# A change to a kernel

A Trainium2 kernel in raw Bass. Each change is traced through the code before it is run; then its result is given, and at the end why.

## The inputs

The reference program's inputs, by name, type and shape:

~~~text
x: float32 [16, 256, 256]
ctx_1024: float32 [16, 256, 256]
L0_xattn_igate_kernel: float32 [768, 8]
L0_xattn_igate_bias: float32 [8]
L0_xattn_fgate_kernel: float32 [768, 8]
L0_xattn_fgate_bias: float32 [8]
L0_xattn_outnorm_weight: float32 [8, 32]
L0_ffn_w12: float32 [8, 1024, 256]
L0_ffn_w3: float32 [8, 256, 512]
L0_ffn_gate_w: float32 [8, 256]
~~~

## The kernel

This version passes the check below. Parts that the changes do not touch are left out, as marked.

~~~python
from contextlib import ExitStack
import numpy as np
import concourse.bass as bass
from concourse import mybir
ALU = mybir.AluOpType
ACT = mybir.ActivationFunctionType
AX = mybir.AxisListType
F32 = mybir.dt.float32
F32R = mybir.dt.float32r
BF16 = mybir.dt.bfloat16
F16 = mybir.dt.float16
I32 = mybir.dt.int32
U32 = mybir.dt.uint32
P = 128
B, S, E = 16, 256, 256
NH, DH = 8, 32
NE, HID = 8, 512
TOPK = 2
NC = S // P
NK = E // P
HG = P // DH
NG = NH // HG
DV = DH + 1
WIDE = 3
N = B * S
NT = N // P
TILES = (N * TOPK + NE * (P - 1)) // P
LANES = TILES + TILES % 2
ROWS = N + 2 * P
ROW = E + NE
KH = HID // P
NX = 4
NI = 8
TURNS = 2
KS = float(DH) ** -0.5
LN_EPS, HEAD_EPS, NORM_EPS = 1e-5, 1e-6, 1e-6
PARTS = 3
# ... lines 38 to 43 stand in the diff
AHEAD = slice(P - LEAD * NH, P)
REST = slice(0, P - LEAD * NH)
PIECES = NE * NK * 2
KEPT = PIECES - B
def wait(eng, sem, value):
    if isinstance(value, int) and value <= 0:
        return
    eng.wait_ge(sem, value)
class Steps:
    def __init__(self, eng, sem, base):
        self.eng, self.sem, self.base, self.n = eng, sem, base, 0
    def then(self, ins):
# ... lines 56 to 62 stand in the diff
    table = nc.dram_tensor("token_table", (ROWS, ROW), F32).ap()
    x_t = x.rearrange("(b c p) e -> b p c e", c=NC, p=P)
    ctx_t = ctx.rearrange("(b c p) e -> b p c e", c=NC, p=P)
# ... lines 66 to 72 stand in the diff
        def sem(name):
            return stack.enter_context(nc.semaphore(name))
        weighs = stack.enter_context(nc.psum_tensor("weighs", [P, 2, 512], F32))
# ... lines 76 to 78 left out
        w12h = sb("w12h", [P, NE, NK, 2 * HID], F32R)
        w12l = sb("w12l", [P, NE, NK, 2 * HID], F32R)
# ... lines 81 to 84 left out
        scores = sb("scores", [P, NT, NE])
        etab = sb("etab", [P, TILES], I32)
        clear = sb("clear", [P, TILES], I32)
        index = sb("index", [P, TILES], U32)
# ... lines 89 to 91 left out
        onwb = sb("onwb", [P, NH, DH], on=early)
# ... lines 93 to 102 left out
        def kept(flat_, b):
            return flat_[:, bass.ds((b + KEPT) * HID, HID)].bitcast(F32).rearrange("p (k s) -> p k s", k=NK)
# ... lines 105 to 113 left out
        zrow = sb("zrow", [P, ROW], on=a)
# ... lines 115 to 123 left out
        KN = [sb(f"kn{i}", [P, E], on=m) for i in range(2)]
        AUG = [sb(f"aug{i}", [P, NC, NH, DV], on=m) for i in range(2)]
        VW = [sb(f"vw{i}", [P, NH, DV], on=m) for i in range(2)]
# ... lines 127 to 133 stand in the diff
        st3 = sb("st3", [P, NC, 6], on=m)
        mv3 = sb("mv3", [P, NC, 2], on=m)
        lnv3 = sb("lnv3", [P, NC], on=m)
        rs3 = sb("rs3", [P, NC], on=m)
        nb3 = sb("nb3", [P, NC], on=m)
        m.close()
        a.close()
# ... lines 141 to 170 stand in the diff
        HD = [sb(f"hd{i}", [P, HID], on=f) for i in range(2)]
        HTH = [sb(f"hth{i}", [P, KH, P], F32R, on=f) for i in range(2)]
        HTL = [sb(f"htl{i}", [P, KH, P], F32R, on=f) for i in range(2)]
        W3H = [sb(f"w3h{i}", [P, KH * E], F32R, on=f) for i in range(2)]
        W3L = [sb(f"w3l{i}", [P, KH * E], F32R, on=f) for i in range(2)]
        MINUS = [t[:, n * HID:(n + 1) * HID] for t in W3H + W3L for n in range(2)]
        YS = [sb(f"ys{i}", [P, E], on=f) for i in range(2)]
        PC = [sb(f"pc{i}", [P, 1], on=f) for i in range(NX)]
        f.close()
        def sems(*names):
# ... lines 181 to 187 stand in the diff
        ln1_steps, ln1_log, ln1_rstd, q_ready, eps_set = sems(
            "ln1_steps", "ln1_log", "ln1_rstd", "q_ready", "eps_set")
        qT_psum, qT_ready, gates_psum, gates_ready, gc_ready = sems(
            "qT_psum", "qT_ready", "gates_psum", "gates_ready", "gc_ready")
        pair_in, pair_dve, pair_act, m_parts, g_parts, g_there, g_rest, parts_out = sems(
            "pair_in", "pair_dve", "pair_act", "m_parts", "g_parts", "g_there", "g_rest", "parts_out")
        abs_ready, log_ready, g_ready, dcol_ready, cols_psum, cols_ready, fm_ready = sems(
            "abs_ready", "log_ready", "g_ready", "dcol_ready", "cols_psum", "cols_ready", "fm_ready")
        wst_in, raw_in, added = two("wst_in"), two("raw_in"), two("added")
        late_in = sems(*(f"late_in_{n}" for n in range(KEPT // 2)))
        w_hi, w_lo, dcol_zero, minus_hi, late_lo = sems("w_hi", "w_lo", "dcol_zero", "minus_hi", "late_lo")
        minus_ready = sem("minus_ready")
        in3, inv3, inx, x_out, row_out = two("in3"), two("inv3"), two("inx"), two("x_out"), two("row_out")
        zeroed, late_consts, y_done, tail_steps = sems("zeroed", "late_consts", "y_done", "tail_steps")
        e_ready, d_ready, s_ready, c_ready = sems("e_ready", "d_ready", "s_ready", "c_ready")
        vw_ready, kv_psum, kvb_ready, pv_group, inter_ready = sems(
            "vw_ready", "kv_psum", "kvb_ready", "pv_group", "inter_ready")
        o0_taken, o1_taken, post_steps, cen_ready, sq_ready = sems(
            "o0_taken", "o1_taken", "post_steps", "cen_ready", "sq_ready")
        z_ready, z_log, nb_ready, sc_ready, mix_steps, x2_ready = sems(
            "z_ready", "z_log", "nb_ready", "sc_ready", "mix_steps", "x2_ready")
        late_steps, var3_log, rstd3, x2n_ready = sems("late_steps", "var3_log", "rstd3", "x2n_ready")
        x2t_psum, x2t_ready, score_psum, score_ready = sems(
            "x2t_psum", "x2t_ready", "score_psum", "score_ready")
        w3_in = two("w3_in")
        r_steps, r_diff, r_exp, r_ones, r_counts, probs_ready, probs_out = sems(
            "r_steps", "r_diff", "r_exp", "r_ones", "r_counts", "probs_ready", "probs_out")
        hots_ready, inverted, tables, codes_in = sems("hots_ready", "inverted", "tables", "codes_in")
# ... lines 216 to 222 stand in the diff
            "ht_psum", "hth_ready", "htl_ready", "y_psum", "ys_ready", "pc_ready")
        w3h_ready, w3l_ready = sems("w3h_ready", "w3l_ready")
# ... lines 225 to 232 left out
        def has(b, back):
            return not isinstance(b, int) or 0 <= b - back < B
        def expert_tiles(eng, step):
            for j in range(NX):
                step(j, j)
            with eng.Fori(1, TILES // NX) as it:
                for x in range(NX):
                    step(it * NX + x, x)
            for x in range(NX):
                step(TILES // NX * NX + x, x)
        def stages(j):
            if not isinstance(j, int):
                return True, True, True
            return j < TILES, j + 1 < TILES, j >= 1
# ... lines 247 to 254 left out
        def three_parts(eng, ops, src, rows_, counter, base_, lo, hi):
            for q in range(lo, hi):
                from_ = src[rows_, :] if q == 0 else rest[rows_, 0, q - 1, :]
                ops.tensor_copy(parts[rows_, 0, q, :], from_).then_inc(counter, 1)
# ... lines 259 to 265 left out
        def _(sp):
            sp.dma_start(X1[0], x_t[0]).then_inc(x1_in[0], 16)
            sp.dma_start(id_f[:], ident).then_inc(consts_in, 16)
            for dst, src in ((gq, gkq), (gk, gkk), (gv, gkv)):
                sp.dma_start(dst[:], src.rearrange("p (k g) -> p k g", k=NK)).then_inc(consts_in, 16)
            sp.dma_start(X1[1], x_t[1]).then_inc(x1_in[1], 16)
            def later_constants():
                for dst, src in ((ib, ibias), (fb, fbias), (io, iota)):
                    sp.dma_start(dst[:], src).then_inc(late_consts, 16)
                sp.dma_start(gate_w[:], gateT.rearrange("p (k g) -> p k g", k=NK)).then_inc(late_consts, 16)
                sp.dma_start(tri[:], trib.rearrange("p (a q) -> p a q", a=2)).then_inc(late_consts, 16)
                sp.dma_start(onwb[:], onw.rearrange("p (h d) -> p h d", h=NH)).then_inc(late_consts, 16)
                sp.wait_ge(zero_rows, 1)
                for at in (N, N + P):
                    sp.dma_start(table[at:at + P, :], zrow[:]).then_inc(zero_out, 16)
                    sp.dma_start(out[at:at + P, :], zrow[:, 0:E]).then_inc(zero_out, 16)
# ... lines 282 to 301 left out
            def load_gates(b, i):
# ... lines 303 to 305 left out
                sp.dma_start(RM[i][0:PARTS, :, :],
                             negM_dram[:, bass.ds(b * NH, NH), :]).then_inc(in3[i], 16)
# ... lines 308 to 331 left out
            def step(b, i):
                o = 1 - i
                if has(b, 0) and not (isinstance(b, int) and b < 2):
# ... lines 335 to 337 left out
                if has(b, 2):
                    sp.wait_ge(s_ready, 2 * NG * (b - 1))
                    sp.dma_start(kept(flat_l, b - 2).rearrange("p k s -> p (k s)"),
                                 w12T[:, bass.ds((b - 2 + KEPT) * HID, HID)]).then_inc(raw_in[i], 16)
                if has(b, 2):
                    wait(sp, x_out[i], 8 * (b - 2 - i))
                    sp.dma_start(X[i][:].rearrange("p c h d -> p c (h d)"), x_t[b - 2]).then_inc(inx[i], 16)
                if has(b, 0) and not (isinstance(b, int) and b < 2):
                    sp.wait_ge(pv_group, NC * (b - 1))
                    load_values(b, i)
                if isinstance(b, int) and b == LEAD - 2:
                    pair_rows(1)
                if isinstance(b, int) and b == LEAD - 1:
                    sp.wait_ge(parts_out, 32 * (1 + PARTS))
                    sp.wait_ge(zero_out, 64)
            def load_late(n):
                at = (KEPT // 2 + n) * HID
                sp.dma_start(room(flat_l, KEPT // 2 + n, HID), w12T[:, at:at + HID]).then_inc(late_in[n], 16)
            for b in range(B + 3):
                step(b, b % 2)
                if b in (B, B + 1):
                    for n in range(4 * (b - B), 4 * (b - B) + 4):
# ... lines 360 to 372 stand in the diff
                sp.dma_start(W3[i][:], w3T[:, bass.ds(e * (KH * E), KH * E)]).then_inc(w3_in[i], 16)
            def order(j, o):
                at = sp.value_load(clear[0:1, bass.ds(j, 1)], min_val=16, max_val=16 * TILES)
                sp.wait_ge(y_added[1 - o], at)
                sp.sem_inc(may_add, 1)
            sp.wait_ge(etab_ready, 1)
            for i in range(2):
# ... lines 380 to 385 stand in the diff
                if j == 0:
                    sp.sem_inc(may_add, 1)
# ... lines 388 to 392 left out
            with sp.Fori(2, (TILES - 2) // 2) as it:
# ... lines 394 to 396 left out
            for j in range((TILES - 2) // 2 * 2, TILES):
                if j + 2 < TILES:
# ... lines 399 to 401 left out
        def _(act):
# ... lines 403 to 406 left out
            def high(piece, src, count, arrived):
                act.wait_ge(arrived, count)
                nc.scalar.copy(flat_h[:, bass.ds(piece * HID, HID)], src).then_inc(w_hi, 1)
            def stage1(b, x):
# ... lines 411 to 414 left out
                if has(b, 1):
                    a_ = b - 1
                    act.wait_ge(qT_psum, a_ + 1)
                    nc.scalar.copy(kept(flat_h, a_).rearrange("p k s -> p (k s)"), bank[o][:]).then_inc(qT_ready, 1)
                if has(b, 2):
# ... lines 420 to 422 left out
                    nc.scalar.copy(GS1[i][:], bank[2 + i][0:2 * NH, 0:S]).then_inc(gates_ready, 1)
# ... lines 424 to 438 left out
            def gate_parts(part, lo, hi):
                rows_ = (AHEAD, REST)[part]
                for q in range(lo, hi):
                    act.wait_ge(g_rest, PARTS * part + q + 1)
                    src = g[rows_, :] if q == 0 else rest[rows_, 1, q - 1, :]
                    nc.scalar.copy(parts[rows_, 1, q, :], src).then_inc(g_parts, 1)
            def decays(part):
# ... lines 446 to 449 left out
                nc.scalar.activation(dcol[rows_, 1, :], negM[rows_, P:S], ACT.Exp, bias=M[rows_, P - 1:P])
                nc.scalar.activation(dcol[rows_, 2:4, :].rearrange("p a s -> p (a s)"), mx[rows_, :], ACT.Exp,
# ... lines 452 to 457 stand in the diff
                    act.wait_ge(late_consts, 16 * N_LATE)
                    forget(0)
# ... lines 460 to 473 left out
            def step(b, i):
                o = 1 - i
                if has(b, 1):
                    act.wait_ge(pv_group, NC * (b - 1) + 1)
                    wait(act, x2_ready, b - 2)
                    nc.scalar.copy(TOT[o][:, 0:NH, :].rearrange("p h d -> p (h d)"),
                                   bank[4][:, 0:NH * DV]).then_inc(o0_taken, 1)
                if has(b, 0):
                    act.wait_ge(kv_psum, b + 1)
                    wait(act, inter_ready, b - 1)
                    for j in range(HG):
                        lo, hi = j * DH, (j + 1) * DH
                        kv = bank[6][lo:hi, 0:NG * HG * DV].rearrange("p (n j d) -> p n j d", n=NG, j=HG)
                        nc.scalar.mul(KVB[i][lo:hi, :, j, :], kv[:, :, j, :], KS).then_inc(kvb_ready, 1)
                if has(b, 3):
                    act.wait_ge(x2t_psum, b - 2)
                    wait(act, score_psum, b - 3)
                    nc.scalar.copy(X2T[:].rearrange("p k s -> p (k s)"), bank[7][:]).then_inc(x2t_ready, 1)
                if has(b, 0):
                    weights(b, 1)
                if isinstance(b, int) and b == 0:
                    forget(1)
                if has(b, 1):
# ... lines 497 to 504 stand in the diff
                if has(b + 1, 0):
                    weights(b + 1, 0)
# ... lines 507 to 509 left out
                    act.wait_ge(z_log, b)
                    wait(act, y_done, b - 1)
                    nc.scalar.activation(sc[:], lnz[:], ACT.Exp, scale=-0.5).then_inc(sc_ready, 1)
# ... lines 513 to 519 stand in the diff
                    gate_parts(1, 0, 2)
                    decays(1)
                    gate_parts(1, 2, 3)
# ... lines 523 to 531 left out
                if has(b, 2):
                    act.wait_ge(x2n_ready, b - 1)
                    act.dma_start(out_t[b - 2], X[i][:].rearrange("p c h d -> p c (h d)")).then_inc(x_out[i], 16)
                    act.dma_start(table_t[b - 2], X2N[i][:]).then_inc(row_out[i], 16)
# ... lines 536 to 543 left out
            nc.scalar.activation(ex[:], first[:], ACT.Exp).then_inc(r_exp, 1)
            def expert(j, x):
                i, o = x % 2, 1 - x % 2
                up, ahead, down = stages(j)
                if up:
                    act.wait_ge(up_ready, 2 * j + 1)
                    wait(act, hd_ready, j - 1)
                    nc.scalar.activation(SG[i][:], bank[2 * i][:], ACT.Silu).then_inc(sg_ready, 1)
                if down:
                    act.wait_ge(ht_psum, j)
                    wait(act, y_psum, j - 2)
                    nc.scalar.copy(HTH[o][:].rearrange("p k s -> p (k s)"), bank[5][:]).then_inc(hth_ready, 1)
                if ahead:
                    act.wait_ge(xt_psum, j + 2)
                    wait(act, up_ready, 2 * j)
                    nc.scalar.copy(XH[o][:].rearrange("p k s -> p (k s)"), bank[4][:, 0:E]).then_inc(xh_ready, 1)
                if up:
# ... lines 561 to 580 stand in the diff
            v = nc.vector
            v.memset(zeros, 0.0).then_inc(pair_dve, 1)
# ... lines 583 to 588 stand in the diff
            def statistics(counter, b, rows_, st_, mv_):
                for c in range(NC):
                    v.bn_stats(st_[:, c, :], rows_[:, c]).then_inc(counter, 1)
# ... lines 592 to 595 left out
            def stage1(b, x):
# ... lines 597 to 599 left out
                if has(b, 1):
# ... lines 601 to 603 left out
                    for c in range(NC):
                        ins = v.tensor_scalar(Q1[o][:, c, :], X1[y][:, c, :], mv1[y][:, c, 0:1],
                                              rs1[y][:, c:c + 1], ALU.subtract, ALU.mult)
# ... lines 607 to 623 left out
            def maxima(part):
# ... lines 625 to 629 left out
                v.tensor_tensor(mx[rows_, :], cs[rows_, :], M[rows_, :], ALU.add).then_inc(g_ready, 1)
                assert st.n == K2, st.n
            def columns(part, from_):
# ... lines 633 to 637 left out
                v.tensor_scalar(cols[:, 2:4, lo:hi], at[:, 2:4], NORM_EPS, LARGEST,
                                ALU.add, ALU.min).then_inc(cols_ready, 1)
# ... lines 640 to 653 left out
            def te(t):
                return t[:].rearrange("p (t e) -> p t e", e=NE)
# ... lines 656 to 674 left out
            def step(b, i):
                pb, lb, o = b - 1, b - 2, 1 - i
# ... lines 677 to 680 left out
                def combine(c):
                    for r_ in range(2):
# ... lines 683 to 686 left out
                        v.scalar_tensor_tensor(C[:, r_, :], dots[:, r_, :], KS, D[:, r_, :],
                                               ALU.mult, ALU.mult).then_inc(c_ready, 1)
                if isinstance(b, int) and b == B + 1:
# ... lines 690 to 698 left out
                    v.tensor_tensor(rows_, rows_, last_vals, ALU.add).then_inc(x2_ready, 1)
                if post:
                    dve.wait_ge(inter_ready, b)
                    dve.wait_ge(pv_group, NC * b)
                    wait(dve, x2_ready, pb - 1)
# ... lines 704 to 706 left out
                    v.tensor_tensor(tot_[:, NH:, :], tot_[:, NH:, :],
                                    bank[5][:, 0:NH * DV].rearrange("p (h d) -> p h d", h=NH),
                                    ALU.add).then_inc(o1_taken, 1)
                if has(b, 0):
                    combine(0)
                if isinstance(b, int) and b == 2:
                    columns(1, bank[7])
                if post:
                    dve.wait_ge(o1_taken, b)
                    dve.wait_ge(o0_taken, b)
                    sums = tot_[:, :, DH]
                    v.scalar_tensor_tensor(wabs[:], sums, -1.0, sums, ALU.mult, ALU.max)
                    st.then(v.tensor_reduce(mu[:], vals, AX.X, ALU.add))
                    v.scalar_tensor_tensor(wden[:].rearrange("p (c h) -> p c h", c=NC),
                                           wabs[:].rearrange("p (c h) -> p c h", c=NC), NORM_EPS,
                                           cols[:, 2:4, bass.ds(pb * NH, NH)], ALU.add, ALU.max)
                    st.then(v.scalar_tensor_tensor(vals, heads(mu), -1.0 / DH, vals, ALU.mult, ALU.add))
                    dve.sem_inc(cen_ready, 1)
                    st.then(v.scalar_tensor_tensor(least[:], wden[:], HEAD_EPS, wden[:], ALU.mult, ALU.mult))
                if late:
                    dve.wait_ge(x2_ready, lb + 1)
                    statistics(late_steps, lb, X[i][:].rearrange("p c h d -> p c (h d)"), st3, mv3)
                if has(b, 0):
                    combine(1)
                if isinstance(b, int) and b == 0:
                    preactivation(1)
# ... lines 733 to 739 stand in the diff
                    dve.wait_ge(rstd3, lb + 1)
                    v.scalar_tensor_tensor(nb3[:], mv3[:, :, 0], -1.0, rs3[:], ALU.mult, ALU.mult).then_inc(nb_ready, 1)
                if isinstance(b, int) and b == 1:
                    three_parts(dve, v, negM, REST, m_parts, 2 * PARTS - 1, 0, PARTS)
                if isinstance(b, int) and b == B + 2:
# ... lines 745 to 747 left out
                if has(b, 3):
                    dve.wait_ge(score_psum, b - 2)
                    v.tensor_copy(scores[:, bass.ds((b - 3) * NC, NC), :],
                                  bank[6][:, NH * DV:NH * DV + NC * NE].rearrange("p (c e) -> p c e", c=NC)
# ... lines 752 to 754 left out
            def over_all(t):
                return t[:].unsqueeze(2).broadcast_to([P, NT, NE])
            def probabilities():
                dve.wait_ge(r_exp, 1)
# ... lines 759 to 767 stand in the diff
            def tile_turns():
                dve.wait_ge(past_psum, 1)
                dve.wait_ge(etab_ready, 1)
                st.then(v.tensor_copy(count[0:1, :], bank[3][0:1, 0:TILES]))
                st.then(v.tensor_tensor(turns[0:1, 1:], count[0:1, 1:], count[0:1, 0:TILES - 1], ALU.not_equal))
                st.then(v.memset(clear[0:1, 0:1], 16))
                dve.wait_ge(slot_consts, 32)
                v.scalar_tensor_tensor(clear[0:1, 1:], turns[0:1, 1:], 16.0, floor16[0:1, 1:],
                                       ALU.mult, ALU.add).then_inc(clear_ready, 1)
            v.memset(zer[:], 0.0)
            dve.wait_ge(score_ready, B)
            top2(EARLY, NT)
            v.tensor_tensor(abf[:], oh1[:], oh2[:], ALU.add).then_inc(r_ones, 1)
            v.tensor_tensor(first[:], m2[:], m1[:], ALU.subtract).then_inc(r_diff, 1)
            dve.wait_ge(r_counts, 1)
            rank = bank[0][:, 0:SCN]
            tot = bank[0][:, SCN:2 * SCN]
            for e in range(NE):
                ins = v.tensor_tensor_scan(te(cum)[:, :, e], tot.rearrange("p (t e) -> p t e", e=NE)[:, :, e], zer[:],
                                           0.0, ALU.add, ALU.add)
            st.then(ins)
            st.then(v.tensor_scalar(nei[:], te(cum)[:, NT - 1, :], float(P - 1), None, ALU.add))
            st.then(v.tensor_scalar(neb[:], nei[:], 7, None, ALU.arith_shift_right))
            st.then(v.tensor_copy(nef[:], neb[:]))
            st.then(v.memset(base[:, 0:1], 0.0))
            st.then(v.tensor_tensor_scan(base[:, 1:], nef[:], zer[:, 0:NE], 0.0, ALU.add, ALU.add))
            st.then(v.tensor_tensor(slotS[:], cum[:], tot, ALU.subtract))
# ... lines 795 to 822 stand in the diff
            token = bank[1][:, 0:TILES]
            st.then(v.scalar_tensor_tensor(fil[:], token, 0.0, spare[:], ALU.is_equal, ALU.mult))
# ... lines 825 to 830 stand in the diff
                v.tensor_tensor(XL[i][:].rearrange("p k s -> p (k s)"), bank[4][:, 0:E],
                                XH[i][:].bitcast(F32).rearrange("p k s -> p (k s)"),
                                ALU.subtract).then_inc(xl_ready, 1)
            def expert(j, x):
                i, o = x % 2, 1 - x % 2
                up, ahead, down = stages(j)
                if down:
                    dve.wait_ge(hth_ready, j)
                    wait(dve, y_psum, j - 2)
                    v.tensor_tensor(HTL[o][:].rearrange("p k s -> p (k s)"), bank[5][:],
                                    HTH[o][:].bitcast(F32).rearrange("p k s -> p (k s)"),
                                    ALU.subtract).then_inc(htl_ready, 1)
                if up:
                    dve.wait_ge(sg_ready, j + 1)
                    dve.wait_ge(up_ready, 2 * (j + 1))
                    wait(dve, ht_psum, j - 1)
                    v.tensor_tensor(HD[i][:], SG[i][:], bank[2 * i + 1][:], ALU.mult).then_inc(hd_ready, 1)
                if ahead:
                    low(j + 1, 1 - i)
                if down:
                    dve.wait_ge(y_psum, j)
                    dve.wait_ge(pc_ready, j)
                    wait(dve, y_added[o], 8 * (j - 1 - o))
                    v.tensor_scalar(YS[o][:], bank[6][:, 0:E], PC[(x - 1) % NX][:, 0:1], None, ALU.mult).then_inc(ys_ready, 1)
                if up:
                    dve.wait_ge(w3h_ready, j + 1)
                    wait(dve, y_psum, j - 1)
                    v.tensor_tensor(W3L[i][:], W3[i][:], W3H[i][:].bitcast(F32), ALU.subtract).then_inc(w3l_ready, 1)
# ... lines 859 to 862 left out
        def _(pool):
# ... lines 864 to 868 left out
            def load_w(piece, i, count):
                wait(pool, w_lo, count)
                pool.sem_inc(pool_carrier, 1)
                q.dma_start(wst[i][:], w12T[:, bass.ds(piece * HID, HID)]).then_inc(wst_in[i], 16)
# ... lines 873 to 905 left out
            def weighted(b, i):
                pool.wait_ge(inv3[i], loaded(b, i, LOADSV))
                wait(pool, kv_psum, b - 1)
                q.tensor_tensor(VW[i][:], AUG[i][:, 0],
                                cols[:, 0, bass.ds(b * NH, NH)].unsqueeze(2).broadcast_to([P, NH, DV]),
                                ALU.mult).then_inc(vw_ready, 1)
            def step(b, i):
                pb, o = b - 2, 1 - i
                if has(b, 2) and not (isinstance(b, int) and b == B + 1):
                    parts_ = [TOT[i][:, c * NH:(c + 1) * NH, 0:DH] for c in range(NC)]
                    pool.wait_ge(sc_ready, pb + 1)
                    for c in range(NC):
                        ins = q.tensor_tensor(parts_[c], parts_[c], sc[:, c * NH:(c + 1) * NH].unsqueeze(2)
                                              .broadcast_to([P, NH, DH]), ALU.mult).then_inc(mix_steps, 1)
                    for c in range(NC):
                        pool.wait_ge(mix_steps, 2 * NC * pb + c + 1)
                        if c == NC - 1:
                            pool.sem_inc(y_done, 1)
                        q.tensor_tensor(parts_[c], parts_[c], onwb[:], ALU.mult).then_inc(mix_steps, 1)
                    pool.wait_ge(inx[i], 8 * (pb - i) + 16)
                    for c in range(NC):
                        pool.wait_ge(mix_steps, 2 * NC * pb + NC + c + 1)
                        ins = q.tensor_tensor(X[i][:, c], X[i][:, c], parts_[c], ALU.add)
                    ins.then_inc(x2_ready, 1)
                if has(b, 3):
                    pool.wait_ge(minus_ready, b - 2)
                    q.dma_start(flat_l[:, bass.ds((b - 3 + KEPT) * HID, HID)], minus[o][:],
                                accum_op=ALU.add).then_inc(added[o], 16)
                if isinstance(b, int) and b == 1:
                    gate_rests(1)
                if isinstance(b, int) and b == LEAD - 1:
# ... lines 937 to 942 left out
            for n in range(KEPT // 2):
                pool.wait_ge(minus_hi, n + 1)
                q.dma_start(flat_l[:, (W1 + n) * HID:(W1 + n + 1) * HID], MINUS[n].bitcast(F32), accum_op=ALU.add).then_inc(late_lo, 16)
            def gather(j):
                x = j % NX
                wait(pool, xt_psum, j - NX + 1)
                wait(pool, pc_ready, j - NX + 1)
                q.indirect_dma_start(out=XG[x][:], out_offset=None, in_=table,
                                     in_offset=bass.IndirectOffsetOnAxis(ap=index[:, j:j + 1], axis=0)
                                     ).then_inc(xg_in[x], 16)
            def add(j):
                o = j % 2
                pool.wait_ge(ys_ready, j + 1)
                pool.wait_ge(may_add, j + 1)
# ... lines 957 to 971 stand in the diff
            for o in range(2):
                pool.wait_ge(y_added[o], 16 * ((TILES + 1 - o) // 2))
        @block.tensor
        def _(pe):
            mm = nc.tensor.matmul
            pe.wait_ge(consts_in, 16 * N_CONST)
# ... lines 978 to 1037 left out
            def values(b, i, c):
# ... lines 1039 to 1044 left out
                for h in range(NH):
# ... lines 1046 to 1048 left out
                    from_ = (hg * 2 + j % 2) * P
# ... lines 1050 to 1052 left out
            def step(b, i):
# ... lines 1054 to 1063 left out
                if late:
                    pe.wait_ge(x2n_ready, b - 2)
                    pe.wait_ge(o1_taken, min(b, B) if isinstance(b, int) else b)
# ... lines 1067 to 1087 left out
                if late:
                    pe.wait_ge(x2t_ready, b - 2)
                    wait(pe, score_ready, b - 3)
                    pe.wait_ge(kvb_ready, min(HG * (b + 1), HG * B) if isinstance(b, int) else HG * (b + 1))
# ... lines 1092 to 1108 left out
            mm(bank[0][:, SCN:2 * SCN], tri[:, 1, :], abf[:], start=True, stop=True).then_inc(r_counts, 1)
# ... lines 1110 to 1119 left out
            def rows(j, x):
                pe.wait_ge(xg_in[x], (16 // NX) * (j - x) + 16)
# ... lines 1122 to 1125 left out
            def expert(j, x):
                i, o = x % 2, 1 - x % 2
                up, ahead, down = stages(j)
                def half_up(half):
                    acc = bank[2 * i + half][:]
                    for k in range(NK):
                        wh = w12h[:, bass.ds(e, 1), k, half * HID:(half + 1) * HID].rearrange("p a h -> p (a h)")
                        wl = w12l[:, bass.ds(e, 1), k, half * HID:(half + 1) * HID].rearrange("p a h -> p (a h)")
                        mm(acc, XH[i][:, k, :], wl, start=(k == 0), stop=False)
                        mm(acc, XL[i][:, k, :], wh, start=False, stop=False)
                        ins = mm(acc, XH[i][:, k, :], wh, start=False, stop=(k == NK - 1))
                    ins.then_inc(up_ready, 1)
                if up:
                    e = pe.value_load(etab[0:1, bass.ds(j, 1)], min_val=0, max_val=NE - 1)
                    pe.wait_ge(xl_ready, j + 1)
                    wait(pe, hd_ready, j - 1)
                    half_up(0)
                if down:
                    pe.wait_ge(hd_ready, j)
                    wait(pe, htl_ready, j - 1)
                    for k in range(KH):
                        ins = nc.tensor.transpose(bank[5][:, k * P:(k + 1) * P], HD[o][:, k * P:(k + 1) * P], id_f[:])
                    ins.then_inc(ht_psum, 1)
                if up:
                    half_up(1)
                if ahead:
                    rows(j + 1, (x + 1) % NX)
                if down:
                    acc = bank[6][:, 0:E]
                    pe.wait_ge(hth_ready, j)
                    pe.wait_ge(w3l_ready, j)
                    wait(pe, ys_ready, j - 1)
                    for k in range(KH):
                        mm(acc, HTH[o][:, k, :], W3L[o][:, k * E:(k + 1) * E], start=(k == 0), stop=False)
                        mm(acc, HTH[o][:, k, :], W3H[o][:, k * E:(k + 1) * E], start=False, stop=False)
                    pe.wait_ge(htl_ready, j)
                    for k in range(KH):
                        ins = mm(acc, HTL[o][:, k, :], W3H[o][:, k * E:(k + 1) * E], start=False, stop=(k == KH - 1))
                    ins.then_inc(y_psum, 1)
# ... lines 1165 to 1171 left out
            for i in range(2):
                pe.wait_ge(added[i], 16 * (B // 2))
# ... lines 1174 to 1180 stand in the diff
    import ml_dtypes
    import concourse.bacc as bacc
    from concourse.bass_utils import run_bass_kernel_spmd as run
    bf = ml_dtypes.bfloat16
    a = {k: np.asarray(v) for k, v in dict(
        x=x, ctx=ctx_1024, ik=L0_xattn_igate_kernel, ib=L0_xattn_igate_bias, fk=L0_xattn_fgate_kernel,
        fb=L0_xattn_fgate_bias, onw=L0_xattn_outnorm_weight, w12=L0_ffn_w12, w3=L0_ffn_w3,
        gate=L0_ffn_gate_w).items()}
    ctx2 = a["ctx"].reshape(N, E)
    gk = np.concatenate([a["ik"], a["fk"]], axis=1).reshape(3, NK, P, 2 * NH).transpose(0, 2, 1, 3).reshape(3, P, -1)
    p, q = np.arange(P)[:, None], np.arange(P)[None, :]
    token = p + P * np.arange(NT)[None, :]
    key, row = np.arange(S) % P, np.arange(HALF)[:, None]
    lgc = np.ones((MROWS, 2, S), np.float32)
    lgc[GROWS:MROWS - 1] = np.stack([key[None] == row, key[None] == row + HALF], axis=1)
    lgc[MROWS - 1] = np.stack([key >= HALF, np.zeros(S)])
    rmc = np.full((MROWS, NH, S), MASKED, np.float32)
    rmc[PARTS:GROWS] = np.tile(np.eye(NH)[:, :, None], (PARTS, 1, S))
    rmc[GROWS:MROWS - 1] = np.where(row > np.arange(S) % HALF, MASKED, 0.0)[:, None]
    ins = {
        "x": a["x"].reshape(N, E),
        "ctx": ctx2,
        "ctxv": np.concatenate([ctx2.reshape(N, NH, DH), np.ones((N, NH, 1), np.float32)], axis=2).reshape(N, NH * DV),
        "ctxT": ctx2.T,
        "gkq": gk[0], "gkk": gk[1], "gkv": gk[2],
        "ibias": np.tile(a["ib"], B)[:, None],
        "fbias": np.tile(a["fb"], B)[:, None],
        "onw": np.broadcast_to(a["onw"].reshape(1, E), (P, E)),
        "w12T": a["w12"].transpose(2, 0, 1).reshape(NK, P, NE, 2 * HID).transpose(1, 2, 0, 3).reshape(P, -1),
        "w3T": a["w3"].transpose(2, 0, 1).reshape(KH, P, NE, E).transpose(1, 2, 0, 3).reshape(P, -1),
        "gateT": np.concatenate([a["gate"].T.reshape(NK, P, NE).transpose(1, 0, 2),
                                 np.zeros((P, NK, WIDE * DV - NE), np.float32)], axis=2).reshape(P, -1),
        "ident": np.eye(P, dtype=np.float32),
        "lgc": lgc.reshape(MROWS, -1).astype(bf),
        "rmc": rmc.reshape(MROWS, -1).astype(bf),
# ... lines 1216 to 1221 stand in the diff
        "spares": (N + 1 + P * (np.arange(TILES) % 2)[None, :] + p).astype(np.float32),
    }
    nc = bacc.Bacc("TRN2", target_bir_lowering=False, num_devices=1)
    arrays, args = {}, []
    for name, v in ins.items():
        arrays["in_" + name] = np.ascontiguousarray(v)
        args.append(nc.dram_tensor("in_" + name, v.shape, mybir.dt.from_np(v.dtype), kind="ExternalInput").ap())
    args.append(nc.dram_tensor("out_rows", _OUT, F32, kind="ExternalOutput").ap())
    build(nc, *args)
    r = run(nc, [arrays], core_ids=[0])
    return r.results[0]["out_rows"][0:N].reshape(B, S, E)
~~~

## The check

Each version is built for the chip and then run in the instruction-level simulator with its race detector on. The run must end, and the outputs must be finite and agree with the reference within bounds. A version can fail by a data race, a semaphore race, a deadlock, NaN or inf, wrong values, a read of memory that it has not written, or a refusal by the build. The simulator fills memory that was never written with NaN and refuses most reads of bytes that still belong to an earlier tile. The race detector takes semaphore waits and drains, with what follows from them, as order. Queue order serves between TensorE's matmuls and transposes, except in the row-tile case below; on another engine it does not order a compute instruction's write after an earlier compute instruction's read, whatever the distance. It also counts as data races, when nothing orders them, two engines on one PSUM bank and 32-partition quadrant, reads included; two matmuls from different row tiles of one tiling mode into one bank and quadrant; and two Pool instructions in which different Q7 cores both read or both write the same 16 partitions, the cores being counted from each operand's start partition. A wait on an engine's compute instruction covers its earlier compute instructions. Most reads of SBUF or PSUM bytes last written under another tensor's name are refused, padding included.

## Change 1, to the kernel above

~~~diff
--- before.py
+++ after.py
@@ -38,6 +38,7 @@
 MASKED = -1e30
 LARGEST = 1e12
 HALF = P // 2
+ROOM = (1 << 14) - P
 GROWS = PARTS * (NH + 1)
 MROWS = GROWS + HALF + 1
 LEAD = 4
@@ -56,7 +57,7 @@
         ins.then_inc(self.sem, 1)
         self.n += 1
         self.eng.wait_ge(self.sem, self.base + self.n)
-def build(nc, x, ctx, ctxv, ctxT, gkq, gkk, gkv, ibias, fbias, onw, w12T, w3T, gateT, ident, lgc, rmc, trib, iota, lanes, codes, places, floors, spares, out):
+def build(nc, x, ctx, ctxv, ctxT, gkq, gkk, gkv, ibias, fbias, onw, w12T, w3T, gateT, ident, lgc, rmc, trib, iota, lanes, tens, codes, places, floors, spares, out):
     gate_dram = nc.dram_tensor("gate_scratch", (B, 2 * NH, S), F32).ap()
     negM_dram = nc.dram_tensor("negM_scratch", (PARTS, B * NH, S), BF16).ap()
     g_dram = nc.dram_tensor("g_scratch", (B, PARTS, NH, S), BF16).ap()
@@ -66,7 +67,7 @@
     ctxv_t = ctxv.rearrange("(b c p) e -> b p c e", c=NC, p=P)
     ctxT_t = ctxT.rearrange("(k p) (b s) -> b p k s", p=P, s=S)
     out_t = out[0:N, :].rearrange("(b c p) e -> b p c e", c=NC, p=P)
-    table_t = table[0:N, 0:E].rearrange("(b c p) e -> b p c e", c=NC, p=P)
+    table_t = table[0:N, :].rearrange("(b c p) e -> b p c e", c=NC, p=P)
     with ExitStack() as stack:
         def sb(name, shape, dt=F32, on=None):
             return (on or stack).enter_context(nc.sbuf_tensor(name, shape, dt))
@@ -127,7 +128,7 @@
         D, C = (sb(n, [P, 2, HG * P], on=m) for n in ("d", "c"))
         X = [sb(f"x3_{i}", [P, NC, NH, DH], on=m) for i in range(2)]
         TOT = [sb(f"tot{i}", [P, NC * NH, DV], on=m) for i in range(2)]
-        X2N = [sb(f"x2n{i}", [P, NC, E], on=m) for i in range(2)]
+        X2N = [sb(f"x2n{i}", [P, NC, ROW], on=m) for i in range(2)]
         X2T = sb("x2t", [P, NC * NK, P], on=m)
         wabs, wden, least, mu, var, z, lnz, sc = (
             sb(n, [P, NC * NH], on=m) for n in ("wabs", "wden", "least", "mu", "var", "z_", "lnz", "sc"))
@@ -141,30 +142,36 @@
         early.close()
         f = ExitStack()
         W3 = [sb(f"w3_{i}", [P, KH * E], on=f) for i in range(2)]
+        SCN = NT * NE
+        chosen = sb("chosen", [P, TOPK * SCN], on=f)
+        ex, den2, p1, p2 = (sb(n, [P, NT], on=f) for n in ("ex", "den2", "p1", "p2"))
+        pa, pb, pw = (sb(n, [P, SCN], on=f) for n in ("pa", "pb", "pw"))
         r = ExitStack()
-        SCN = NT * NE
         def rt(name, w, dt=F32):
             return sb(name, [P, w], dt, on=r)
-        m1, m2, first, ex, den2, p1, p2, zer = (
-            rt(n, NT) for n in ("m1", "m2", "first", "ex", "den2", "p1", "p2", "zer"))
-        ta, tb, oh1, oh2, s2, pw, cum, slotS = (
-            rt(n, SCN) for n in ("ta", "tb", "oh1", "oh2", "s2", "pw", "cum", "slotS"))
+        m1, m2, first, zer = (rt(n, NT) for n in ("m1", "m2", "first", "zer"))
+        ta, tb, s2, cum, slotS = (rt(n, SCN) for n in ("ta", "tb", "s2", "cum", "slotS"))
+        both = rt("both", TOPK * SCN)
+        oh1, oh2 = (chosen[:, k * SCN:(k + 1) * SCN] for k in range(TOPK))
         abf = rt("abf", SCN, BF16)
-        slot = rt("slot", TOPK * NT)
-        j16, p16 = (rt(n, TOPK * NT, BF16) for n in ("j16", "p16"))
-        sloti, sj, sp_ = (rt(n, TOPK * NT, I32) for n in ("sloti", "sj", "sp_"))
+        slot, sloti = rt("slot", TOPK * NT), rt("sloti", TOPK * NT, I32)
+        place_turn = sb("place_turn", [P, 2, TOPK * NT], I32, on=r)
+        pj16 = sb("pj16", [P, 2, TOPK * NT], BF16, on=r)
+        p16, j16 = pj16[:, 0], pj16[:, 1]
         nef, base = rt("nef", NE), rt("base", NE + 1)
         nei, neb = rt("nei", NE, I32), rt("neb", NE, I32)
         OHP = [sb(f"ohp{i}", [P, P, NI], F16, on=r) for i in range(TURNS)]
         OHN = [sb(f"ohn{i}", [P, LANES, NI], F16, on=r) for i in range(TURNS)]
         SAME = [sb(f"same{i}", [P, LANES, NI], F16, on=r) for i in range(TURNS)]
         lane16, code = sb("lane16", [P, P, NI], BF16, on=r), rt("code", TOPK * NT, F16)
+        tile16 = sb("tile16", [P, LANES, NI], BF16, on=r)
         place, ge, past = rt("place", 1), rt("ge", NE - 1), rt("past", 1)
         wrap = rt("wrap", TILES)
         fil, count, turns = rt("fil", TILES), rt("count", TILES), rt("turns", TILES)
         floor16, spare = rt("floor16", TILES), rt("spare", TILES)
         r.close()
         XG = [sb(f"xg{i}", [P, ROW], on=f) for i in range(NX)]
+        XP = [sb(f"xp{i}", [P, ROW], on=f) for i in range(NX - 1)]
         XH = [sb(f"xh{i}", [P, NK, P], F32R, on=f) for i in range(2)]
         XL = [sb(f"xl{i}", [P, NK, P], F32R, on=f) for i in range(2)]
         SG = [sb(f"sg{i}", [P, HID], on=f) for i in range(2)]
@@ -181,7 +188,7 @@
             return tuple(sem(n) for n in names)
         def two(name):
             return [sem(f"{name}_{i}") for i in range(2)]
-        consts_in, zero_rows, zero_out = sems("consts_in", "zero_rows", "zero_out")
+        consts_in, zero_rows, zero_out, pad_zero = sems("consts_in", "zero_rows", "zero_out", "pad_zero")
         dve_carrier, pool_carrier = sems("dve_carrier", "pool_carrier")
         gate_out = two("gate_out")
         x1_in, ct1_in = ([sem(f"{n}_{i}") for i in range(4)] for n in ("x1_in", "ct1_in"))
@@ -216,7 +223,7 @@
         same_ready, past_ready, past_psum, etab_ready = sems("same_ready", "past_ready", "past_psum", "etab_ready")
         clear_ready, may_add, slot_consts, mask_rows = sems("clear_ready", "may_add", "slot_consts", "mask_rows")
         y_added = two("y_added")
-        xg_in = [sem(f"xg_in_{i}") for i in range(NX)]
+        xg_in, xp_in = [sem(f"xg_in_{i}") for i in range(NX)], sem("xp_in")
         xt_psum, xh_ready, xl_ready, up_ready, sg_ready, hd_ready = sems(
             "xt_psum", "xh_ready", "xl_ready", "up_ready", "sg_ready", "hd_ready")
         ht_psum, hth_ready, htl_ready, y_psum, ys_ready, pc_ready = sems(
@@ -360,13 +367,11 @@
                         load_late(n)
             sp.wait_ge(pv_group, NC * B)
             sp.dma_start(lane16[:], lanes.rearrange("p (q m) -> p q m", m=NI)).then_inc(codes_in, 16)
+            sp.dma_start(tile16[:], tens.rearrange("p (q m) -> p q m", m=NI)).then_inc(codes_in, 16)
             sp.dma_start(code[:], codes).then_inc(codes_in, 16)
             sp.dma_start(place[:], places).then_inc(codes_in, 16)
             sp.dma_start(floor16[:], floors).then_inc(slot_consts, 16)
             sp.dma_start(spare[:], spares).then_inc(slot_consts, 16)
-            sp.wait_ge(probs_ready, 1)
-            sp.dma_start(table[0:N, E:ROW].rearrange("(t p) e -> p t e", p=P),
-                         pw[:].rearrange("p (t e) -> p t e", e=NE)).then_inc(probs_out, 16)
             def load_w3(j, i):
                 wait(sp, w3l_ready, j - 1)
                 e = sp.value_load(etab[0:1, bass.ds(j, 1)], min_val=0, max_val=NE - 1)
@@ -380,6 +385,13 @@
                 sp.wait_ge(added[i], 16 * (B // 2))
             load_w3(0, 0)
             load_w3(1, 1)
+            sp.wait_ge(probs_ready, 1)
+            for i in range(2):
+                sp.wait_ge(row_out[i], 16 * (B // 2))
+            for j in range(NX - 1):
+                sp.wait_ge(xg_in[j], 16)
+            sp.dma_start(table[0:N, E:ROW].rearrange("(t p) e -> p t e", p=P),
+                         pw[:].rearrange("p (t e) -> p t e", e=NE)).then_inc(probs_out, 16)
             sp.wait_ge(clear_ready, 1)
             for j in range(4):
                 load_w3(j + 2, j % 2)
@@ -452,6 +464,7 @@
                                      scale=-1.0).then_inc(dcol_ready, 1)
             nc.scalar.preload_act_table_set("natural_log_exp_and_others")
             act.wait_ge(eps_set, 1)
+            act.wait_ge(pad_zero, 1)
             for b in range(B + 3):
                 stage1(b, b % 4)
                 if b == 9:
@@ -497,8 +510,9 @@
                     act.wait_ge(cen_ready, b)
                     wait(act, row_out[o], 8 * (b - 1 - o))
                     wait(act, x2t_psum, b - 2)
-                    nc.scalar.activation(X2N[o][:].rearrange("p c (h d) -> p (c h) d", h=NH),
-                                         TOT[o][:, :, 0:DH], ACT.Square).then_inc(sq_ready, 1)
+                    nc.scalar.activation(X2N[o][:, :, 0:E].rearrange("p c (h d) -> p c h d", h=NH),
+                                         TOT[o][:, :, 0:DH].rearrange("p (c h) d -> p c h d", c=NC),
+                                         ACT.Square).then_inc(sq_ready, 1)
                 if has(b, 2):
                     act.wait_ge(late_steps, 2 * NC * (b - 1))
                     power(rs3[:], lnv3[:], mv3[:, :, 1], 0, var3_log, b - 1, rstd3)
@@ -513,7 +527,7 @@
                 if has(b, 2):
                     act.wait_ge(nb_ready, b - 1)
                     for c in range(NC):
-                        ins = nc.scalar.activation(X2N[i][:, c, :], X[i][:, c].rearrange("p h d -> p (h d)"),
+                        ins = nc.scalar.activation(X2N[i][:, c, 0:E], X[i][:, c].rearrange("p h d -> p (h d)"),
                                                    ACT.Identity, bias=nb3[:, c:c + 1], scale=rs3[:, c:c + 1])
                     ins.then_inc(x2n_ready, 1)
                 if isinstance(b, int) and b == 1:
@@ -561,20 +575,26 @@
                     act.wait_ge(w3_in[i], 8 * (j - i) + 16)
                     wait(act, y_psum, j - 1)
                     nc.scalar.copy(W3H[i][:], W3[i][:]).then_inc(w3h_ready, 1)
+                if isinstance(j, int) and j == 0:
+                    weigh(0, 0)
                 if ahead:
                     weigh(j + 1, (x + 1) % NX)
             def weigh(j, x):
-                act.wait_ge(xg_in[x], (16 // NX) * (j - x) + 16)
+                if isinstance(j, int) and j < NX - 1:
+                    act.wait_ge(xp_in, 16 * (NX - 1))
+                    from_ = XP[x]
+                else:
+                    act.wait_ge(xg_in[x], (16 // NX) * (j - x) + 16)
+                    from_ = XG[x]
                 wait(act, ys_ready, j - NX + 1)
                 e = act.value_load(etab[0:1, bass.ds(j, 1)], min_val=0, max_val=NE - 1)
-                nc.scalar.copy(PC[x][:], XG[x][:, bass.ds(e + E, 1)]).then_inc(pc_ready, 1)
+                nc.scalar.copy(PC[x][:], from_[:, bass.ds(e + E, 1)]).then_inc(pc_ready, 1)
             act.wait_ge(past_psum, 1)
             nc.scalar.copy(etab[0:1, :], bank[3][0:1, 0:TILES]).then_inc(etab_ready, 1)
             act.wait_ge(etab_ready, 1)
             act.wait_ge(tables, 1)
             act.wait_ge(xt_psum, 1)
             nc.scalar.copy(XH[0][:].rearrange("p k s -> p (k s)"), bank[4][:, 0:E]).then_inc(xh_ready, 1)
-            weigh(0, 0)
             expert_tiles(act, expert)
         @block.vector
         def _(dve):
@@ -583,6 +603,9 @@
             v.memset(eps[:, 0:1], LN_EPS)
             v.memset(eps[:, 1:2], HEAD_EPS).then_inc(eps_set, 1)
             v.memset(zrow[:], 0.0).then_inc(zero_rows, 1)
+            for i in range(2):
+                ins = v.memset(X2N[i][:, :, E:ROW], 0.0)
+            ins.then_inc(pad_zero, 1)
             v.memset(dcol, 0.0).then_inc(dcol_zero, 1)
             dve.wait_ge(consts_in, 16 * N_CONST)
             v.tensor_tensor(gc[:], gk[:], gv[:], ALU.add).then_inc(gc_ready, 1)
@@ -733,7 +756,8 @@
                     maxima(1)
                 if post:
                     dve.wait_ge(sq_ready, b)
-                    st.then(v.tensor_reduce(var[:], X2N[o][:].rearrange("p c (h d) -> p (c h) d", h=NH), AX.X, ALU.add))
+                    st.then(v.tensor_reduce(var[:].rearrange("p (c h) -> p c h", c=NC),
+                                            X2N[o][:, :, 0:E].rearrange("p c (h d) -> p c h d", h=NH), AX.X, ALU.add))
                     v.scalar_tensor_tensor(z[:], var[:], 1.0 / DH, least[:], ALU.mult, ALU.add).then_inc(z_ready, 1)
                     assert st.n == K3, st.n
                 if late:
@@ -759,9 +783,9 @@
                 st.then(v.tensor_scalar(den2[:], ex[:], 1.0, None, ALU.add))
                 st.then(v.reciprocal(p1[:], den2[:]))
                 st.then(v.tensor_tensor(p2[:], ex[:], p1[:], ALU.mult))
-                st.then(v.tensor_tensor(te(ta), te(oh1), over_all(p1), ALU.mult))
-                st.then(v.tensor_tensor(te(tb), te(oh2), over_all(p2), ALU.mult))
-                v.tensor_tensor(pw[:], ta[:], tb[:], ALU.add).then_inc(probs_ready, 1)
+                st.then(v.tensor_tensor(te(pa), te(oh1), over_all(p1), ALU.mult))
+                st.then(v.tensor_tensor(te(pb), te(oh2), over_all(p2), ALU.mult))
+                v.tensor_tensor(pw[:], pa[:], pb[:], ALU.add).then_inc(probs_ready, 1)
             def tile_experts():
                 st.then(v.tensor_scalar(ge[:], base[:, 1:NE], place[:, 0:1], None, ALU.is_le))
                 v.tensor_reduce(past[:], ge[:], AX.X, ALU.add).then_inc(past_ready, 1)
@@ -795,28 +819,27 @@
             st.then(v.tensor_tensor(slotS[:], slotS[:], rank, ALU.add))
             st.then(v.scalar_tensor_tensor(te(slotS), base[:, 0:NE].unsqueeze(1).broadcast_to([P, NT, NE]), float(P),
                                            te(slotS), ALU.mult, ALU.add))
-            for k, oh in enumerate((oh1, oh2)):
-                st.then(v.tensor_tensor(ta[:], oh[:], slotS[:], ALU.mult))
-                st.then(v.tensor_reduce(slot[:].rearrange("p (t k) -> p t k", k=TOPK)[:, :, k], te(ta), AX.X, ALU.add))
+            st.then(v.tensor_tensor(both[:].rearrange("p (k n) -> p k n", k=TOPK),
+                                    chosen[:].rearrange("p (k n) -> p k n", k=TOPK),
+                                    slotS[:].unsqueeze(1).broadcast_to([P, TOPK, SCN]), ALU.mult))
+            st.then(v.tensor_reduce(slot[:].rearrange("p (t k) -> p k t", k=TOPK),
+                                    both[:].rearrange("p (k t e) -> p k t e", k=TOPK, e=NE), AX.X, ALU.add))
             st.then(v.tensor_copy(sloti[:], slot[:]))
-            v.tensor_scalar(sj[:], sloti[:], 7, None, ALU.arith_shift_right)
-            st.then(v.tensor_scalar(sp_[:], sloti[:], P - 1, None, ALU.bitwise_and))
-            v.tensor_copy(j16[:], sj[:])
-            st.then(v.tensor_copy(p16[:], sp_[:]))
+            v.tensor_scalar(place_turn[:, 0], sloti[:], P - 1, None, ALU.bitwise_and)
+            st.then(v.tensor_scalar(place_turn[:, 1], sloti[:], ROOM, None, ALU.bitwise_and))
+            st.then(v.tensor_copy(pj16[:], place_turn[:]))
             def hots(m):
                 i, cut = m % TURNS, slice(m * NI, (m + 1) * NI)
                 def over(t, n):
                     return t[:, cut].unsqueeze(1).broadcast_to([P, n, NI])
                 wait(dve, inverted, m - TURNS + 1)
-                v.tensor_tensor(SAME[i][:], lane16[:, 0:LANES, :], over(j16, LANES), ALU.is_equal).then_inc(same_ready, 1)
+                v.tensor_tensor(SAME[i][:], tile16[:], over(j16, LANES), ALU.is_equal).then_inc(same_ready, 1)
                 v.tensor_tensor(OHP[i][:], lane16[:], over(p16, P), ALU.is_equal)
                 dve.wait_ge(same_ready, m + 1)
                 v.tensor_tensor(OHN[i][:], SAME[i][:], over(code, LANES), ALU.mult).then_inc(hots_ready, 1)
-            dve.wait_ge(codes_in, 48)
+            dve.wait_ge(codes_in, 64)
             tile_experts()
             for m in range(TOPK * NT // NI):
-                if m == 1:
-                    probabilities()
                 hots(m)
             tile_turns()
             dve.wait_ge(inverted, TOPK * NT // NI)
@@ -825,6 +848,7 @@
             st.then(v.tensor_scalar(wrap[:], token, 0.0, float(N + 1), ALU.is_lt, ALU.mult))
             st.then(v.scalar_tensor_tensor(count[:], token, -1.0, wrap[:], ALU.add, ALU.add))
             v.tensor_tensor(index[:], count[:], fil[:], ALU.add).then_inc(tables, 1)
+            probabilities()
             def low(j, i):
                 dve.wait_ge(xh_ready, j + 1)
                 wait(dve, up_ready, 2 * (j - 1))
@@ -957,15 +981,20 @@
                 q.indirect_dma_start(out=out, out_offset=bass.IndirectOffsetOnAxis(ap=index[:, j:j + 1], axis=0),
                                      in_=YS[o][:], in_offset=None, compute_op=ALU.add).then_inc(y_added[o], 16)
             pool.wait_ge(tables, 1)
-            pool.wait_ge(probs_out, 16)
             for i in range(2):
                 pool.wait_ge(x_out[i], 16 * (B // 2))
                 pool.wait_ge(row_out[i], 16 * (B // 2))
             pool.wait_ge(zero_out, 64)
             for j in range(NX - 1):
                 gather(j)
+            pool.wait_ge(probs_out, 16)
+            gather(NX - 1)
+            for j in range(NX - 1):
+                q.indirect_dma_start(out=XP[j][:], out_offset=None, in_=table,
+                                     in_offset=bass.IndirectOffsetOnAxis(ap=index[:, j:j + 1], axis=0)
+                                     ).then_inc(xp_in, 16)
             for j in range(TILES + 1):
-                if j + NX - 1 < TILES:
+                if 1 <= j < TILES - NX + 1:
                     gather(j + NX - 1)
                 if j >= 1:
                     add(j - 1)
@@ -1174,7 +1203,8 @@
             pe.wait_ge(late_lo, 16 * (KEPT // 2))
             rows(0, 0)
             busy(6)
-            expert_tiles(pe, expert)
+            for j in range(TILES + 1):
+                expert(j, j % NX)
 _OUT = (ROWS, E)
 def kernel(x, ctx_1024, L0_xattn_igate_kernel, L0_xattn_igate_bias, L0_xattn_fgate_kernel,
            L0_xattn_fgate_bias, L0_xattn_outnorm_weight, L0_ffn_w12, L0_ffn_w3, L0_ffn_gate_w):
@@ -1216,6 +1246,7 @@
         "trib": np.concatenate([p < q, np.ones((P, P))], axis=1).astype(bf),
         "iota": np.broadcast_to(q, (P, P)).astype(np.float32),
         "lanes": np.broadcast_to(np.repeat(np.arange(P), NI), (P, P * NI)).astype(bf),
+        "tens": np.broadcast_to(np.repeat(P * np.arange(LANES), NI), (P, LANES * NI)).astype(bf),
         "codes": np.repeat(np.where(token < N // 2, token + 1, token - N), TOPK, axis=1).astype(np.float16),
         "places": p.astype(np.float32),
         "floors": np.broadcast_to(16 * np.maximum((np.arange(TILES) - 1) // 2, 0), (P, TILES)).astype(np.float32),
~~~

### Trace

1. The hunks in order.
- `ROOM = (1 << 14) - P` is a mask constant; `tens` is a new input.
- `table_t` spans all of ROW = 264 columns, and `X2N` grows to [P, 2, 264].
- `chosen`, `ex`, `den2`, `p1`, `p2`, `pa`, `pb`, `pw` move from `r` to `f`; `both`, `place_turn`, `pj16`, `tile16` are new in `r`; `XP` (three tiles) follows `XG`.
- `pad_zero` and `xp_in` are new semaphores.
- SP loads `tile16`, and its probability DMA moves after `load_w3(1, 1)`.
- ACT waits on `pad_zero`, slices `X2N`, moves `weigh(0, 0)`, and takes j < 3 from `XP`.
- DVE clears pads, fuses the slot arithmetic, and calls `probabilities()` after `tables`.
- Pool issues three gathers before `probs_out`, then gather 3, then three `XP` gathers. PE unrolls its tile loop.

2. Constants. TILES = (8192 + 1016) // 128 = 71, LANES = 72, NT = 32, SCN = 256. The dict order `iota, lanes, tens, codes` matches `build`'s arguments. `tens` is 72 × 8 wide, as `tile16` is. DVE waits `codes_in` at 64, which equals four DMAs: lanes, tens, codes, places.

3. Do the new slot numbers survive bf16? The highest slot is 71·128 − 1 = 9087, below 16384, so `& ROOM` (16256) gives 128·turn with turn ≤ 70. `tens` reaches 128·71 = 9088. A multiple of 128 with at most seven significant bits is exact in bf16, and places up to 127 are too. The comparison `tile16 == j16` therefore equals the old comparison of turn numbers. Two unsynchronised ANDs write the two halves of `place_turn`; the second is a `st.then`, whose wait covers the first. The copy to `pj16` is waited on as well.

4. The fused reduction. `both` is [P, 2, 256], from `chosen` and a broadcast `slotS`. The reduce reads [P, 2, 32, 8] over X and writes `slot` as [P, 2, 32] with element step 2, so its memory order stays (t k), the order `codes` uses. Both halves of `chosen` are written through the names `oh1` and `oh2`, which are slices of that one tensor, so the read is under the same tensor name. Three free dimensions fit the 4-D layout the SBUF page of the Trainium skill describes.

5. The widened `X2N`. Square writes `X2N[o][:, :, 0:E]` as [P, 2, 8, 32], and `TOT` splits the same way. `var` becomes [P, 2, 8] in the order it had. The normalising activation writes 0:E only, so columns 256 to 263 come solely from the DVE memsets. The second memset increments `pad_zero`, which covers the first, and ACT waits for 1 before the loop that issues `table_t[b - 2]`. Nothing read is unwritten. `X2N` sits in `m`, which closes before `a` and `early`, so their tensors do not share its bytes. PE's reads of it are in omitted lines.

6. Does the table see conflicting writes? Row DMAs now write zeros to E:ROW, and SP later writes `pw` there. SP waits `row_out[i]` at 16·8 = 128 for both i, which is every row DMA. It also waits `xg_in[0..2]` at 16, so the three early gathers have finished reading. Gather 3 and the `XP` gathers wait `probs_out`. Both directions are ordered by full DMA counts.

7. Could SP's `xg_in[0] >= 16` be met by another increment? The next increment of `xg_in[0]` is gather(4), at j = 1, behind Pool's `probs_out` wait, which needs SP's DMA, which needs that very wait passed. Only the first gather can satisfy it. `xp_in` gets three increments of 16 and is waited on only at 48, the total.

8. The gather range by hand. `1 <= j < 68` gives gathers 4 to 70; gathers 0 to 3 precede the loop. All 71 are issued once. At gather(4) Pool needs `xt_psum >= 1` and `pc_ready >= 1`.
ACT: in expert(0) it does Silu, XH, W3H, then `weigh(0, 0)` from `XP[0]`, then `weigh(1, 1)`. Expert(1) does `weigh(2, 2)`, expert(2) does `weigh(3, 3)` from `XG[3]` at 16, and expert(3) does `weigh(4, 0)` at 4·4 + 16 = 32. From the Fori on, j is not an int, so `XG` is chosen. XG[3] was gathered after the probabilities landed.

9. Is there a cycle? `probabilities()` itself waits on `r_exp` only, long done. SP reaches its wait after two W3 loads whose `w3l_ready` waits are skipped. The early gathers need `tables`, `x_out`, `row_out` and `zero_out`. DVE's `probabilities()` stands before `low(0)` but waits on nothing from the experts. W3H is copied before `weigh(0, 0)`, so DVE's W3L does not hang on `xp_in`. First reads of `pc_ready` come in expert(1). No cycle is visible.

10. Reused bytes. In `r`, `m1` to `zer` take 512 B, `ta` to `slotS` 5120 B, `both` 2048 B. `XG` covers 0 to 4224 and `XP` up to 7392, so gathers overwrite `first`, `cum` and part of `both`. Does anything still read those? ACT reads `first` for `ex`, and DVE's `r_exp` wait now comes after `tables`. But `tile_turns` waits `etab_ready`, a later ACT instruction, before `tables`; that closes it. DVE's own reads precede `tables`. `probabilities()` reads only `f` tensors, which the gathers do not touch.
XH reuses `both`, `abf` and the slot tensors after ACT's `tables` wait. XL reuses `OHP`; DVE waited `inverted`, so PE's reads are done.

11. The shift of everything behind. `r` starts 5632 B later and ends near byte 37200 of `f`; W3H, which `MINUS` uses early, starts near 41696 instead of 32896. `MINUS` does not meet `r`. What tail-phase tensors of `m` now lie under `lane16`, `tile16` or `MINUS` depends on allocations left out (among lines 89 to 123), and the writer of `MINUS` is left out too. The total cannot be formed either. This remains an open risk, with no printed line showing a fault.

12. PE's unrolled loop. j runs 0 to 71 with x = j % 4; j = 71 has `up` and `ahead` false and `down` true, as in the old tail. Waits become plain integers with equal values; `rows(4, 0)` waits 32. The loop variable `e` is reloaded per tile before `half_up` uses it.

13. Weighing. The printed lines show no unordered access, and every count agrees. The riskiest new access is SP's late write of `pw` into table columns that gathers read; `sp.wait_ge(xg_in[j], 16)` with Pool's `probs_out` wait closes it. The residual risk is a race from the shifted addresses of step 11. The forecast is a pass.

Verdict before the run: it passes the check (chance of passing: 68 in 100).

### Result

The version passed the check. It also gave the right result on a Trainium2 chip.

## Why change 1 passed

A near version failed with a data race:

~~~text
RaceCondition: Single-core race (core 0)
WRITE(token_table) without proper synchronization with prior op READ(token_table) that updates xg_in_0 to 16, but this WRITE only waited on xg_in_0 >= 0. Both are SDMA packets (numbered per (queue, engine) ring, over the whole run, in the order their producers registered them): prior is packet #44 on SWDGE queue 0 (qPoolDynamic) engine 0; current is packets on HWDGE queue of SP (qSPDynamicHW) engines 0,1,2,3,4,5,6,7,8,9,10,11,12,13,14,15 (#250 on engine 0): different DMA queues, and nothing but a waited semaphore orders packets across queues. Remedy: wait the earlier DMA's semaphore before iss [cut]
[cut]
~~~

From that version to this one:

~~~diff
--- before.py
+++ after.py
@@ -389,4 +389,6 @@
             for i in range(2):
                 sp.wait_ge(row_out[i], 16 * (B // 2))
+            for j in range(NX - 1):
+                sp.wait_ge(xg_in[j], 16)
             sp.dma_start(table[0:N, E:ROW].rearrange("(t p) e -> p t e", p=P),
                          pw[:].rearrange("p (t e) -> p t e", e=NE)).then_inc(probs_out, 16)
@@ -987,4 +989,5 @@
                 gather(j)
             pool.wait_ge(probs_out, 16)
+            gather(NX - 1)
             for j in range(NX - 1):
                 q.indirect_dma_start(out=XP[j][:], out_offset=None, in_=table,
@@ -992,5 +995,5 @@
                                      ).then_inc(xp_in, 16)
             for j in range(TILES + 1):
-                if j + NX - 1 < TILES:
+                if 1 <= j < TILES - NX + 1:
                     gather(j + NX - 1)
                 if j >= 1:
~~~

The change lets Pool start `gather(0)` to `gather(2)` before the probabilities are in the table. Each gather reads from `table` into an `XG` tile that is `ROW` = 264 columns wide, so it also reads columns 256 to 263. SP then writes `pw` into `table[0:N, E:ROW]`, so that write must follow those reads.

The near version lacked `sp.wait_ge(xg_in[j], 16)` for j = 0, 1, 2. Its message names a WRITE of `token_table` from SP's queue against a prior READ that "updates xg_in_0 to 16", with the write waiting only for `xg_in_0 >= 0`. That read is `gather(0)`. The waits on `row_out` order only the row writes. The added loop waits for 16 on each of three semaphores, and no later gather can meet them early, because `gather(4)` stands behind `pool.wait_ge(probs_out, 16)`.

That same wait orders the later reads: `gather(NX - 1)` and the `XP` gathers, which fetch the weights. Moving `gather(NX - 1)` left it behind `probs_out` in both versions.

The rule comes from the message and from the Trainium skill's page on DMA: different queues are not ordered, and a completed semaphore wait is what orders them. In the starting kernel every gather followed `pool.wait_ge(probs_out, 16)`.

The trace in hindsight. Step 6 decided it, naming the `xg_in` waits and Pool's `probs_out` wait; step 7 closed the chance of another increment meeting them. Step 8 has one false sentence: "From the Fori on, j is not an int". After the loop, `step(TILES // NX * NX + x, x)` passes the integers 68 to 71; `XG` is chosen there because `j < NX - 1` fails. Its conclusion stands. Step 1 says that `chosen`, `pa` and `pb` move from `r` to `f`; they are new tensors in `f`, and only `ex`, `den2`, `p1`, `p2` and `pw` moved. The byte figures 5632, 7392, 41696 and 32896 recount correctly, and 37200 is near the end of `r`, as step 11 says. Step 5 left PE's reads of `X2N` to omitted lines, and step 11 left open, on omitted allocations, what the shifted tensors overlie; the pass settles these for the checker, and the chip run gave the right result.

To carry over. When gathers are moved ahead of a DMA that writes part of the same DRAM rows, check that the writing queue's waits, with what follows from them, cover each early gather's completion, and that later reads wait on the write.
